# Graph network layer: node MLP, edge attention, aggregation by destination

A Trainium2 kernel in raw Bass, and a series of changes to it. Each change is traced through the code, then its result is given.

Edges lie as 128 rows of `C` columns, and `dst_ext` holds each row's destinations with one extra column on either side: column 0 for the edge before the row and column `C + 1` for the edge after it. The engines run separate programs in one block, ordered only by counted semaphores such as `s_idx`, `s_attr` and `s_setup`. After its memsets the vector engine compares neighbouring destinations into `down`; if any pair decreases, a branch on the vector engine and GpSimd ranks the edges, scatters them through DRAM and reloads them in order. The sync engine moves node rows in and out of `xm` for the node part, while GpSimd gathers node rows for the edges in `K` chunks of two batches. Segment maxima and sums are scanned along and across rows, and the pass `third` forms the messages, sums them per destination and has GpSimd scatter the results into `out`.

## The inputs

The reference program's inputs, by name, type and shape:

~~~text
x: float32 [100000, 32]
src: int32 [25000]
dst: int32 [25000]
edge_attr3_2x32: float32 [25000, 2, 32]
L0_gnn_W1: float32 [32, 32]
L0_gnn_b1: float32 [32]
L0_gnn_W2s: float32 [32, 64]
L0_gnn_b2s: float32 [64]
L0_gnn_W2d: float32 [32, 64]
L0_gnn_b2d: float32 [64]
L0_gnn_attn: float32 [1, 2, 32]
~~~

## The kernel

This version passes the check below. Parts that the changes do not touch are left out, as marked.

~~~python
import concourse.bass as bass
from concourse import mybir
from contextlib import ExitStack
def gnn_kernel(nc, x, src, dst, edge_attr, W1, b1, W2s, b2s, W2d, b2d, attn, out):
    fp32, bf16, i32 = mybir.dt.float32, mybir.dt.bfloat16, mybir.dt.int32
    ALU, ACT, AX = mybir.AluOpType, mybir.ActivationFunctionType, mybir.AxisListType
    ds = bass.ds
    N, F = x.shape
    E, H, _ = edge_attr.shape
    HF = H * F
    P = 128
    G = P // F
    EPS, SLOPE = 1e-5, 0.2
    C = -(-E // P)
    LASTROW = E - (P - 1) * C
    CC = 28
    K = C // CC
    assert C == K * CC
    NOWHERE = 2 * N
    COLS = (16, 12)
    OFF = (0, 16)
    UNITS = tuple([(c, min(2 * G, n - c)) for c in range(0, n, 2 * G)] for n in COLS)
    UPC = sum(len(u) for u in UNITS)
    BIG = 1.5e38
    WARM_UPS = 22
    SP_ = 2500
    SN = E // SP_
    KEY = 1 << 15
    assert SN * SP_ == E and P * C < KEY
    PN = 125
    NN = N // PN
    PA = 112
    U = 4 * G
    MU = NN // U // K
    MU0 = NN // U - (K - 1) * MU
    MN, MN0 = MU * U, MU0 * U
    assert NN == MN0 + (K - 1) * MN and MU <= MU0 and N == PN * NN
    MS = 4
    x_n = x.rearrange("(p n) f -> p n f", p=PN)
    out_n = out.rearrange("(p n) f -> p n f", p=PN)
    BIAS_STEPS = 9
    WEIGHT_DMAS = 16 * 7
    r_e = edge_attr.rearrange("e h f -> e (h f)")
    ctx = ExitStack()
    with ctx:
        def sb(name, shape, dt=fp32):
            return ctx.enter_context(nc.sbuf_tensor(name, shape, dt))
        def pb(name):
            return ctx.enter_context(nc.psum_tensor(name, [P, 512], fp32))
        def sem(name):
            return ctx.enter_context(nc.semaphore(name))
# ... lines 52 to 57 left out
        BIAS = {"b2s": (0, G * HF), "b2sd": (G * HF, 2 * G * HF), "b1": (2 * G * HF, 2 * G * HF + G * F)}
        NB = 2 * G * HF + G * F
        PARTS = (0, 32, 64)
# ... lines 61 to 111 left out
        stdm = sb("stdm", [P, MN0])
        rstdm = sb("rstdm", [P, MN0])
        htm = [sb(f"htm{j}", [P, 4 * PN]) for j in (0, 1)]
        fwd = sb("fwd", [P, H, C])
        full = sb("full", [P, H, C])
        prob = sb("prob", [P, H, C])
        bwd = sb("bwd", [P, H, C])
        alpha = [sb(f"alpha{b}", [P, H, COLS[b]]) for b in (0, 1)]
        left_max = sb("left_max", [F, P + 1])
        left_sum = sb("left_sum", [F, P + 1])
        right_max = sb("right_max", [F, P + 1])
        right_sum = sb("right_sum", [F, P + 1])
        carry = [sb(f"carry{r}", [P, 2, H]) for r in (0, 1)]
        flat2 = lambda v: v[:].rearrange("p a b -> p (a b)")
        down, real, keep, moved = (flat2(sqm)[:, i * C:(i + 1) * C] for i in range(4))
        others = flat2(base)[:, 0:SP_].bitcast(i32)
        others_key = flat2(base)[:, SP_:2 * SP_]
        others_no = flat2(sqm)[:, MN0 * F - SP_:]
        differ = flat2(xcm)[:, MN0 * F - SP_:]
        own_key, own_no = score[:, 0, :], score[:, 1, :]
        smaller, place = fwd[:, 0, :], fwd[:, 1, :]
        iota_i = flat2(prob)[:, 0:C].bitcast(i32)
        iota_o = flat2(xcm)[:, MN0 * F - SP_:].bitcast(i32)
        place_i = flat2(prob)[:, C:2 * C].bitcast(i32)
        col_place = sb("col_place", [P, 1], i32)
        col_src = sb("col_src", [P, 1], i32)
        col_dst = sb("col_dst", [P, 1], i32)
        col_attr = sb("col_attr", [P, HF])
        z = [xce[b][:].rearrange("p s c f -> p (s c f)").rearrange("p (c h f) -> p c h f", h=H, f=F) for b in (0, 1)]
        cont_f = [sb(f"cont_f{b}", [P, F, COLS[b]]) for b in (0, 1)]
        taken = {"xcm": 0, "sqm": 0}
        def reuse(a, b, name="xcm"):
            at = taken[name]
            taken[name] += a * b
            return flat2({"xcm": xcm, "sqm": sqm}[name])[:, at:at + a * b].rearrange("p (a b) -> p a b", b=b)
        msg = [reuse(F, COLS[b]) for b in (0, 1)]
        run = [reuse(F, COLS[b], "sqm") for b in (0, 1)]
# ... lines 149 to 160 left out
        ps_te = pb("ps_te")
        ps_en = pb("ps_en")
        ps_s = pb("ps_s")
        ps_b = pb("ps_b")
        ps_tm = pb("ps_tm")
        ps_om = [pb(f"ps_om{j}") for j in (0, 1)]
        ps_row = pb("ps_row")
        src_sorted = nc.dram_tensor("src_sorted", [P * C, 1], i32, kind="Internal").ap()
        dst_sorted = nc.dram_tensor("dst_sorted", [P * C, 1], i32, kind="Internal").ap()
        attr_sorted = nc.dram_tensor("attr_sorted", [P * C, HF], fp32, kind="Internal").ap()
        s_zero = sem("s_zero")
        s_pads = sem("s_pads")
        s_idx = sem("s_idx")
        s_w = sem("s_w")
        s_attr = sem("s_attr")
        s_ident = sem("s_ident")
        s_const = sem("s_const")
        s_blocks = sem("s_blocks")
        s_load = [sem(f"s_load{h}") for h in (0, 1)]
        s_store = [sem(f"s_store{h}") for h in (0, 1)]
        s_flag0 = sem("s_flag0")
        s_downs = sem("s_downs")
        s_down = sem("s_down")
        s_flag = sem("s_flag")
        s_iota = sem("s_iota")
        s_others = sem("s_others")
        s_prep = sem("s_prep")
# ... lines 188 to 266 left out
        def chunks(engine, body):
            body(0)
            with engine.Fori(1, K) as k:
                body(k)
        def chunks_and_last(engine, body):
            body(0)
            with engine.Fori(1, K - 1) as k:
                body(k)
            body(K - 1)
        def later(k):
            return not isinstance(k, int) or k > 0
        def part(m, h):
            first = isinstance(m, int) and m == 0
            units = range(MS) if h == 0 else range(MS, MU0 if first else MU)
            return units, 2 * m + h, 0 if first else (m - 1) * MU + MU0
        def is_last(k):
            return isinstance(k, int) and k == K - 1
        batches = [(b, i, c, n) for b in (0, 1) for i, (c, n) in enumerate(UNITS[b])]
        unit_no = {(b, i): q for q, (b, i, _, _) in enumerate(batches)}
        THIRD = ((1, 0), (0, COLS[1]))
        assert UNITS[1][0] == UNITS[0][0]
        unit_no3 = {}
        for b, _ in THIRD:
            for i in range(len(UNITS[b])):
                unit_no3[b, i] = len(unit_no3)
        def biased(which):
            c0, c1 = BIAS[which]
            return bias_parts[:, c0:c1]
        def unit_end(k, b):
            return UPC * k + unit_no[b, len(UNITS[b]) - 1] + 1
        block = ctx.enter_context(nc.Block())
        @block.sync
        def _(sp):
            sp.wait_ge(s_zero, 1)
            sp.dma_start(dst_ext[0:1, 1:C + 2], dst[0:C + 1].rearrange("(p c) -> p c", p=1)).then_inc(s_idx, 16)
            inner = bass.AP(tensor=dst.tensor, offset=dst.offset + C - 1, ap=[[C, P - 2], [1, C + 2]])
            sp.dma_start(dst_ext[1:P - 1, 0:C + 2], inner).then_inc(s_idx, 16)
            sp.dma_start(dst_ext[P - 1:P, 0:LASTROW + 1],
                         dst[(P - 1) * C - 1:E].rearrange("(p c) -> p c", p=1)).then_inc(s_idx, 16)
            def move(n0, u0, u1, out_of_x):
                for p0, p1 in ((0, PA), (PA, PN)):
                    here = xm[p0:p1, u0 * U:u1 * U, :]
                    if out_of_x:
                        sp.dma_start(here, x_n[p0:p1, ds(n0 + u0 * U, (u1 - u0) * U), :]).then_inc(s_load[u0 > 0], 16)
                    else:
                        sp.dma_start(out_n[p0:p1, ds(n0 + u0 * U, (u1 - u0) * U), :], here).then_inc(s_store[u0 > 0], 16)
            move(0, 0, MS, True)
            move(0, MS, MU0, True)
            sp.wait_ge(s_pads, 1)
            for p0, p1, c in ((0, PA, C), (PA, P - 1, C), (P - 1, P, LASTROW)):
                sp.dma_start(er[p0:p1, 0:c, :],
                             r_e[p0 * C:p0 * C + (p1 - p0 - 1) * C + c, :].rearrange("(p c) j -> p c j", c=c)
                             ).then_inc(s_attr, 16)
            def turn(m, n0, units, u_end, more=True):
                for h, (u0, u1) in enumerate(((0, MS), (MS, units))):
                    sp.wait_ge(s_done, u_end - units + u1)
                    move(n0, u0, u1, False)
                    if more:
                        sp.wait_ge(s_store[h], 32 * (m + 1))
                        move(n0 + units * U, u0, u1 if h == 0 else MU, True)
            turn(0, 0, MU0, MU0)
            with sp.Fori(1, K - 1) as m:
                turn(m, (m - 1) * MN + MN0, MU, m * MU + MU0)
            turn(K - 1, (K - 2) * MN + MN0, MU, (K - 1) * MU + MU0, more=False)
        @block.gpsimd
        def _(pool):
            nc.gpsimd.memset(ident[:], 0.0).then_inc(s_ident, 1)
            pool.wait_ge(s_ident, 1)
            nc.gpsimd.affine_select(out=ident[:], in_=ident[:], compare_op=ALU.not_equal, fill=1.0, base=0,
                                    pattern=[[-1, P]], channel_multiplier=1).then_inc(s_ident, 1)
            pool.wait_ge(s_flag, 1)
            flag = pool.value_load(unsorted[0:1, 0:1], min_val=0, max_val=1)
            with pool.If(flag != 0):
                nc.gpsimd.iota(iota_i, pattern=[[1, C]], base=0, channel_multiplier=C).then_inc(s_iota, 1)
                nc.gpsimd.iota(iota_o, pattern=[[1, SP_]], base=0, channel_multiplier=0).then_inc(s_iota, 1)
                with pool.Fori(0, SN) as j:
                    nc.gpsimd.dma_start(others, dst[ds(j * SP_, SP_)].rearrange("(a c) -> a c", a=1).to_broadcast([P, SP_])
                                        ).then_inc(s_others, 16)
                    pool.wait_ge(s_piece, j + 1)
                    pool.sem_inc(s_go, 1)
                with pool.Fori(0, C) as c:
                    pool.wait_ge(s_col, 4 * c + 4)
                    pool.sem_inc(s_go, 1)
                    for sorted_, col in ((src_sorted, col_src[:]), (dst_sorted, col_dst[:]), (attr_sorted, col_attr[:])):
                        nc.gpsimd.indirect_dma_start(sorted_, bass.IndirectOffsetOnAxis(ap=col_place[:], axis=0), col, None,
                                                     bounds_check=P * C - 1, oob_is_err=False).then_inc(s_colscat, 16)
                pool.wait_ge(s_colscat, 3 * 16 * C)
                rows_of = lambda v, w: v.rearrange("(p c) w -> p (c w)", p=P)
                nc.gpsimd.dma_start(src_idx[:, 0:C], rows_of(src_sorted, 1)).then_inc(s_reload, 16)
                nc.gpsimd.dma_start(flat2(er), rows_of(attr_sorted, HF)).then_inc(s_reload, 16)
                one = lambda a, b: dst_sorted[a:b, :].rearrange("(p c) w -> p (c w)", p=1)
                nc.gpsimd.dma_start(dst_ext[0:1, 1:C + 2], one(0, C + 1)).then_inc(s_reload, 16)
                nc.gpsimd.dma_start(dst_ext[P - 1:P, 0:C + 1], one((P - 1) * C - 1, P * C)).then_inc(s_reload, 16)
                nc.gpsimd.dma_start(dst_ext[1:P - 1, 0:C + 2],
                                    bass.AP(tensor=dst_sorted.tensor, offset=dst_sorted.offset + C - 1, ap=[[C, P - 2], [1, C + 2]])
                                    ).then_inc(s_reload, 16)
                pool.wait_ge(s_again, 2)
            def gather(k):
                for b in (0, 1):
                    pool.wait_ge(s_ring, 2 * k + b + 1)
                    if later(k):
                        pool.wait_ge(s_ecent, 2 * k + b - 1)
                        pool.wait_ge(s_kept, 2 * k + b - 1)
                    pool.sem_inc(s_begun, 1)
                    for j in range(COLS[b]):
                        for side, idx in ((0, idx_s[b]), (1, idx_d[b])):
                            nc.gpsimd.indirect_dma_start(
                                xe[b][:, side, j, :], None, x,
                                bass.IndirectOffsetOnAxis(ap=idx[:, j:j + 1], axis=0)).then_inc(s_gather[b], 16)
            chunks(pool, gather)
            for h in (0, 1):
                pool.wait_ge(s_store[h], 32 * K)
            def scatter(k):
                for place3, (b, _) in enumerate(THIRD):
                    pool.wait_ge(s_scidx, 2 * k + place3 + 1)
                    for i, (c, m) in enumerate(UNITS[b]):
                        pool.wait_ge(s_row, UPC * k + unit_no3[b, i] + 1)
                        pool.sem_inc(s_begun, 1)
                        for j in range(c, c + m):
                            nc.gpsimd.indirect_dma_start(
                                out, bass.IndirectOffsetOnAxis(ap=ring[b][:, j:j + 1], axis=0),
                                rows[b][:, j, :], None, bounds_check=N - 1, oob_is_err=False).then_inc(s_scat[b], 16)
            chunks(pool, scatter)
            pool.wait_ge(s_fixs, 1)
            nc.gpsimd.indirect_dma_start(
                out, bass.IndirectOffsetOnAxis(ap=fix_idx[:], axis=0), fix_rows[:], None,
                bounds_check=N - 1, oob_is_err=False).then_inc(s_fixed, 16)
            for b in (0, 1):
                pool.wait_ge(s_scat[b], 16 * COLS[b] * K)
            pool.wait_ge(s_fixed, 16)
        @block.scalar
        def _(act):
            act.wait_ge(s_zero, 1)
            act.dma_start(src_idx[0:P - 1, 0:C], src[0:(P - 1) * C].rearrange("(p c) -> p c", c=C)).then_inc(s_idx, 16)
            act.dma_start(src_idx[P - 1:P, 0:LASTROW], src[(P - 1) * C:E].rearrange("(p c) -> p c", p=1)).then_inc(s_idx, 16)
            act.wait_ge(s_zero, 2)
            nc.scalar.activation(er[96:P, LASTROW:C, :], zeros[96:P, :].rearrange("p (a j) -> p a j", a=1
# ... lines 404 to 408 left out
            for dest, v in ((bias[:, 0:G * HF], b2s), (b2d_row[:], b2d), (bias[:, 2 * G * HF:NB], b1)):
                m = v.shape[0]
                act.dma_start(dest, bass.AP(tensor=v.tensor, offset=v.offset, ap=[[0, P], [0, G], [1, m]])).then_inc(s_w, 16)
            act.dma_start(attn_all[:], attn.rearrange("a h f -> a (h f)").to_broadcast([P, HF])).then_inc(s_w, 16)
            act.wait_ge(s_const, 1)
            act.wait_ge(s_w, WEIGHT_DMAS)
# ... lines 415 to 419 left out
            def rows_of(buffer, units):
                return buffer[0:PN, units[0] * U:(units[-1] + 1) * U]
            def node_square(m, h):
                units, before, _ = part(m, h)
                act.wait_ge(s_mcent, before + 1)
                nc.scalar.activation(rows_of(sqm, units), rows_of(xcm, units), ACT.Square).then_inc(s_msq, 1)
            def node_sqrt(m, h):
                units, before, _ = part(m, h)
                act.wait_ge(s_mvar, before + 1)
                nc.scalar.activation(rows_of(stdm, units), rows_of(varm, units), ACT.Sqrt, scale=1.0 / F,
                                     bias=eps[0:PN, :]).then_inc(s_mstd, 1)
            def node_relu(m, h):
                units, _, u0 = part(m, h)
                for j in units:
                    act.wait_ge(s_tm, u0 + j + 1)
                    if not isinstance(u0, int) or u0 + j - 1 > 0:
                        act.wait_ge(s_om, u0 + j - (j > 0))
                    nc.scalar.activation(htm[j % 2][:], ps_tm[:, 0:4 * PN], ACT.Relu).then_inc(s_htm, 1)
            def edge_relu(k, b, i):
                c, n = UNITS[b][i]
                q = UPC * k + unit_no[b, i]
                act.wait_ge(s_te, q + 1)
                if later(k) or unit_no[b, i] > 1:
                    act.wait_ge(s_b, q - 1)
                nc.scalar.activation(hte[unit_no[b, i] % 2][:, 0:n * 2 * F], ps_te[:, 0:n * 2 * F], ACT.Relu).then_inc(s_hte, 1)
            def edge_small(k, b, i):
                c, n = UNITS[b][i]
                q = UPC * k + unit_no[b, i]
                act.wait_ge(s_s, q + 1)
                if later(k) or unit_no[b, i]:
                    act.wait_ge(s_leak, q)
                nc.scalar.activation(small_s[:, 0:n * HF], ps_s[:, 0:n * HF], ACT.Copy,
                                     scale=SLOPE).then_inc(s_small, 1)
# ... lines 453 to 482 left out
            def third(k):
                for place3, (b, off) in enumerate(THIRD):
                    t = 2 * k + place3 + 1
                    if later(k):
                        act.wait_ge(s_run, t - 2)
                    nc.scalar.activation(
                        cont_f[b][:, :, 1:COLS[b]],
                        cont[:, ds(k * CC + off + 1, COLS[b] - 1)].rearrange("p (a c) -> p a c", a=1).to_broadcast([P, F, COLS[b] - 1]),
                        ACT.Copy).then_inc(s_contf, 1)
                    act.wait_ge(s_z, t)
                    nc.scalar.activation(z[b], z[b], ACT.Exp).then_inc(s_ez, 1)
                    act.wait_ge(s_run, t)
                    nc.scalar.activation(run_t[b], run[b][:].rearrange("p f c -> p c f"), ACT.Copy).then_inc(s_runt, 1)
                    for i, (c, n) in enumerate(UNITS[b]):
                        q = UPC * k + unit_no3[b, i]
                        act.wait_ge(s_tu, q + 1)
                        if later(k) or unit_no3[b, i]:
                            act.wait_ge(s_ou, q)
                        nc.scalar.activation(ut[:, 0:n * F], ps_te[:, 0:n * F], ACT.Copy).then_inc(s_ut, 1)
            chunks(act, third)
        @block.tensor
        def _(pe):
            pe.wait_ge(s_downs, 1)
            nc.tensor.matmul(ps_row[0:1, 0:1], downs[:], ones_col[:], start=True, stop=True).then_inc(s_down, 1)
            pe.wait_ge(s_ident, 2)
            def node_units(m, h):
                units, before, u0 = part(m, h)
                pe.wait_ge(s_mnorm, before + 1)
                def transposes(j):
                    if not isinstance(u0, int) or u0 + j > 0:
                        pe.wait_ge(s_htm, u0 + j)
                    for g in range(4):
                        a = j * U + g * G
                        m = nc.tensor.transpose(ps_tm[:, g * PN:(g + 1) * PN],
                                                xcm[0:PN, a:a + G, :].rearrange("p a f -> p (a f)"),
                                                ident[0:PN, 0:PN])
                    m.then_inc(s_tm, 1)
# ... lines 520 to 540 left out
            def edge_transposes(k, b, i):
                c, n = UNITS[b][i]
                q = UPC * k + unit_no[b, i]
                if later(k) or unit_no[b, i]:
                    pe.wait_ge(s_hte, q)
                for g in range(n // G):
                    for side in (0, 1):
                        m = nc.tensor.transpose(ps_te[:, (2 * g + side) * P:(2 * g + side + 1) * P],
                                                xce[b][:, side, c + g * G:c + (g + 1) * G, :].rearrange("p c f -> p (c f)"), ident[:])
                m.then_inc(s_te, 1)
            def warm_up():
                for _ in range(WARM_UPS):
                    nc.tensor.matmul(ps_row[:, 0:G * HF], ones[:], biased("b2s"), start=True, stop=True)
# ... lines 554 to 571 left out
                        def products(ps, m, which, factors):
                            for g in range(n // G):
                                o = ps[:, g * G * m:(g + 1) * G * m]
                                nc.tensor.matmul(o, ones[:], biased(which), start=True, stop=False)
                                for f, (rows_t, w) in enumerate(factors):
                                    last_mm = nc.tensor.matmul(o, rows_t[g], w[:], start=False, stop=f == len(factors) - 1)
                            return last_mm
# ... lines 579 to 588 left out
            for r, (left, right) in enumerate(((left_max, right_max), (left_sum, right_sum))):
                pe.wait_ge(s_ends, 6 * r + 2)
                nc.tensor.transpose(ps_row[0:H, 0:P], fwd[:, :, C - 1], ident[:]).then_inc(s_rowt, 1)
                pe.wait_ge(s_ends, 6 * r + 4)
                nc.tensor.transpose(ps_en[0:H, 0:P], bwd[:, :, 0], ident[:]).then_inc(s_rowt, 1)
                pe.wait_ge(s_ends, 6 * r + 5)
                nc.tensor.transpose(ps_s[:, 0:H], left[0:H, 0:P], ident[0:H, 0:H])
                pe.wait_ge(s_ends, 6 * r + 6)
                nc.tensor.transpose(ps_s[:, H:2 * H], right[0:H, 1:P + 1], ident[0:H, 0:H]).then_inc(s_rowt, 1)
            def third(k):
                for place3, (b, _) in enumerate(THIRD):
                    pe.wait_ge(s_runt, 2 * k + place3 + 1)
                    for i, (c, n) in enumerate(UNITS[b]):
                        q = UPC * k + unit_no3[b, i]
                        again = later(k) or unit_no3[b, i]
                        if again:
                            pe.wait_ge(s_ut, q)
                        for g in range(n // G):
                            m = nc.tensor.transpose(ps_te[:, g * P:(g + 1) * P],
                                                    run_t[b][:, c + g * G:c + (g + 1) * G, :].rearrange("p c f -> p (c f)"),
                                                    ident[:])
                        m.then_inc(s_tu, 1)
                        pe.wait_ge(s_ut, q + 1)
                        if again:
                            pe.wait_ge(s_row, q)
                        for g in range(n // G):
                            m = nc.tensor.matmul(ps_b[:, g * G * F:(g + 1) * G * F], ut[:, g * P:(g + 1) * P],
                                                 w1_blocks[:], start=True, stop=True)
                        m.then_inc(s_ou, 1)
            chunks(pe, third)
            nc.tensor.transpose(ps_row[0:F, 0:P], run[0][:, :, COLS[0] - 1], ident[:]).then_inc(s_fixt, 1)
            pe.wait_ge(s_fix, 1)
            nc.tensor.transpose(ps_row[:, P:P + F], left_sum[:, 0:P], ident[0:F, 0:F]).then_inc(s_fixt, 1)
            pe.wait_ge(s_fix, 2)
            nc.tensor.transpose(ps_row[0:F, 2 * P:3 * P], fix_in[:], ident[:]).then_inc(s_fixt, 1)
            pe.wait_ge(s_fix, 3)
            nc.tensor.matmul(ps_row[:, 3 * P:3 * P + F], fix_t[:], w1_blocks[0:F, 0:F], start=True, stop=True).then_inc(s_fixt, 1)
        @block.vector
        def _(dve):
            V = nc.vector
            V.memset(src_idx[96:P, LASTROW:C], 0)
            V.memset(dst_ext[0:1, 0:1], NOWHERE)
            V.memset(dst_ext[96:P, LASTROW:C + 2], NOWHERE).then_inc(s_zero, 1)
            V.memset(zeros[:], 0.0).then_inc(s_zero, 1)
            V.memset(ones_col[:], 1.0)
# ... lines 634 to 638 left out
            for b in (0, 1):
                V.memset(cont_f[b][:, :, 0:1], 0.0)
            V.memset(closed_sum[:], 0.0)
            V.memset(left_max[:, 0:1], -BIG)
            V.memset(left_sum[:, 0:1], 0.0)
            V.memset(right_max[:, P:P + 1], -BIG)
            V.memset(right_sum[:, P:P + 1], 0.0)
            V.memset(ones[:], 1.0).then_inc(s_const, 1)
            def indices(k, b):
                c = k * CC + OFF[b]
                V.tensor_copy(idx_s[b][:], src_idx[:, ds(c, COLS[b])])
                return V.tensor_scalar(idx_d[b][:], dst_ext[:, ds(c + 1, COLS[b])], float(N - 1), None, ALU.min)
            dve.wait_ge(s_idx, 16 * 5)
            V.tensor_tensor(down[:], dst_ext[:, 1:C + 1], dst_ext[:, 2:C + 2], ALU.is_gt).then_inc(s_flag0, 1)
            dve.wait_ge(s_flag0, 1)
            V.reduce_sum(downs[:], down[:], AX.X).then_inc(s_downs, 1)
            for b in (0, 1):
                indices(0, b).then_inc(s_ring, 1)
            dve.wait_ge(s_down, 1)
            V.tensor_scalar(unsorted[:], ps_row[0:1, 0:1], 1.0, None, ALU.min).then_inc(s_flag, 1)
            dve.wait_ge(s_flag, 1)
            flag = dve.value_load(unsorted[0:1, 0:1], min_val=0, max_val=1)
            with dve.If(flag != 0):
                dve.wait_ge(s_attr, 48)
                dve.wait_ge(s_iota, 2)
                prep = (lambda: V.tensor_copy(own_no, iota_i),
                        lambda: V.tensor_copy(others_no, iota_o),
                        lambda: V.tensor_scalar(own_key, dst_ext[:, 1:C + 1], float(KEY), None, ALU.mult),
                        lambda: V.memset(place, 0.0),
                        lambda: V.tensor_scalar(smaller, dst_ext[:, 1:C + 1], float(N), None, ALU.is_ge),
                        lambda: V.scalar_tensor_tensor(place, own_no, -float(E), smaller, ALU.add, ALU.mult))
                for n, f in enumerate(prep):
                    f().then_inc(s_prep, 1)
                    dve.wait_ge(s_prep, n + 1)
                with V.Fori(0, SN) as j:
                    dve.wait_ge(s_others, 16 * j + 16)
                    V.tensor_scalar(others_key, others, float(KEY), None, ALU.mult).then_inc(s_prep, 1)
                    with V.Fori(0, C) as c:
                        dve.wait_ge(s_prep, len(prep) + 1 + 2 * j)
                        V.scalar_tensor_tensor(differ, others_key, own_key[:, ds(c, 1)], others_no,
                                               ALU.subtract, ALU.add).then_inc(s_differ, 1)
                        dve.wait_ge(s_differ, j * C + c + 1)
                        V.tensor_scalar(differ, differ, own_no[:, ds(c, 1)], None, ALU.is_lt, ALU.add,
                                        accum_out=smaller[:, ds(c, 1)]).then_inc(s_count, 1)
                        dve.wait_ge(s_count, j * C + c + 1)
                    V.tensor_tensor(place, place, smaller, ALU.add).then_inc(s_prep, 1)
                    dve.wait_ge(s_prep, len(prep) + 2 + 2 * j)
                    V.tensor_scalar(own_no, own_no, -float(SP_), None, ALU.add).then_inc(s_piece, 1)
                    dve.wait_ge(s_piece, j + 1)
                V.tensor_copy(place_i, place).then_inc(s_place, 1)
                dve.wait_ge(s_place, 1)
                with V.Fori(0, C) as c:
                    for to, of in ((col_place, place_i), (col_src, src_idx), (col_dst, dst_ext[:, 1:])):
                        V.tensor_copy(to[:], of[:, ds(c, 1)]).then_inc(s_col, 1)
                    V.tensor_copy(col_attr[:], er[:, ds(c, 1), :].rearrange("p a j -> p (a j)")).then_inc(s_col, 1)
                    dve.wait_ge(s_colscat, 48 * c + 48)
                dve.wait_ge(s_reload, 16 * 5)
                for b in (0, 1):
                    indices(0, b).then_inc(s_again, 1)
            count = [0]
            def step(ins):
                count[0] += 1
                ins.then_inc(s_setup, 1)
                dve.wait_ge(s_setup, count[0])
            step(V.tensor_copy(dst_f[:], dst_ext[:, 0:C + 2]))
            here = dst_f[:, 1:C + 1]
            step(V.tensor_scalar(real[:], here, float(N), None, ALU.is_lt))
            step(V.tensor_tensor(cont[:], here, dst_f[:, 0:C], ALU.is_equal))
            step(V.tensor_tensor(cnext[:], here, dst_f[:, 2:C + 2], ALU.is_equal))
            step(V.tensor_tensor(cont[:], cont[:], real[:], ALU.mult))
            step(V.tensor_tensor(cnext[:], cnext[:], real[:], ALU.mult))
            step(V.tensor_scalar(last[:], cnext[:], -1.0, 1.0, ALU.mult, ALU.add))
            step(V.tensor_tensor_scan(head[:], cont[:], cont[:], 1.0, ALU.mult, ALU.mult))
            step(V.tensor_tensor_scan(tail[:, ::-1], cnext[:, ::-1], cnext[:, ::-1], 1.0, ALU.mult, ALU.mult))
            V.tensor_copy(whole[:, 0, :], head[:, C - 1:C].to_broadcast([P, F])).then_inc(s_whole, 1)
            V.tensor_copy(whole[:, 1, :], tail[:, 0:1].to_broadcast([P, F])).then_inc(s_whole, 1)
            step(V.tensor_scalar(reset[:], cont[:], -1.0, BIG, ALU.add, ALU.mult))
            step(V.tensor_scalar(reset_next[:], cnext[:], -1.0, BIG, ALU.add, ALU.mult))
            step(V.tensor_scalar(reset_head[:], head[:], -1.0, BIG, ALU.add, ALU.mult))
            step(V.tensor_scalar(reset_tail[:], tail[:], -1.0, BIG, ALU.add, ALU.mult))
# ... lines 719 to 725 left out
            def over(v):
                return v.rearrange("p (a b) -> p a b", b=1).to_broadcast([*v.shape, F])
            def node_norm(m, h):
# ... lines 729 to 736 left out
                dve.wait_ge(s_msum, t)
                V.scalar_tensor_tensor(ac, over(total), -1.0 / F, a, ALU.mult, ALU.add).then_inc(s_mcent, 1)
                yield
                dve.wait_ge(s_msq, t)
# ... lines 741 to 744 left out
                dve.wait_ge(s_mrstd, t)
                V.tensor_tensor(ac, ac, over(rstd), ALU.mult).then_inc(s_mnorm, 1)
                yield
            def node_add(m, h, j):
                _, _, u0 = part(m, h)
                o = xm[0:PN, j * U:(j + 1) * U, :].rearrange("p a f -> p (a f)")
                dve.wait_ge(s_om, u0 + j + 1)
                V.tensor_tensor(o, ps_om[j % 2][0:PN, :], o, ALU.add).then_inc(s_done, 1)
            steps = [0]
            def split(ins):
                steps[0] += 1
                ins.then_inc(s_bias, 1)
                dve.wait_ge(s_bias, steps[0])
            dve.wait_ge(s_rowt, 1)
# ... lines 759 to 781 left out
            def edge_norm(k, b):
# ... lines 783 to 790 left out
                dve.wait_ge(s_esum, t)
                V.scalar_tensor_tensor(ac, over(sume[:, 0:2 * n]), -1.0 / F, a, ALU.mult, ALU.add).then_inc(s_ecent, 1)
                yield
                dve.wait_ge(s_esq, t)
# ... lines 795 to 798 left out
                dve.wait_ge(s_erstd, t)
                V.tensor_tensor(ac, ac, over(rstde[:, 0:2 * n]), ALU.mult).then_inc(s_enorm, 1)
                yield
            def edge_unit(k, b, i):
# ... lines 803 to 810 left out
                V.tensor_tensor(flat(er[:, cols, :]), ps_en[:, 0:m * HF], flat(er[:, cols, :]),
                                ALU.mult).then_inc(s_er, 1)
                dve.wait_ge(s_b, q + 1)
                dve.wait_ge(s_kept, 2 * k + b + 1)
                V.tensor_tensor(flat(base[:, cols, :]), ps_b[:, 0:m * F], flat(base[:, cols, :]), ALU.add).then_inc(s_base, 1)
            def edge_score(k, b, only_score=False):
                t, n = 2 * k + b + 1, COLS[b]
                cols = ds(k * CC + OFF[b], n)
                dve.wait_ge(s_base, unit_end(k, b))
                V.tensor_tensor(leak[b][:], leak[b][:], attn_all[:].rearrange("p (a j) -> p a j", a=1).to_broadcast([P, n, HF]),
                                ALU.mult).then_inc(s_watt, 1)
                if not only_score:
                    edge_max(k, b)
# ... lines 824 to 828 left out
            def edge_products(k, b):
                return er[:, ds(k * CC + OFF[b], COLS[b]), :].rearrange("p c (h f) -> p (c h) f", h=H)
            def edge_max(k, b):
                V.reduce_max(mxe[:, 0:H * COLS[b]], edge_products(k, b), AX.X).then_inc(s_mx, 1)
            def edge_shift(k, b):
                dve.wait_ge(s_mx, 2 * k + b + 1)
                rr = edge_products(k, b)
                V.tensor_tensor(rr, rr, over(mxe[:, 0:H * COLS[b]]), ALU.subtract).then_inc(s_shift, 1)
            def chunk(k):
                for b in (0, 1):
# ... lines 839 to 859 left out
            def less(h):
                dve.wait_ge(s_right, h + 1)
                V.tensor_tensor(prob[:, h, :], score[:, h, :], full[:, h, :], ALU.subtract).then_inc(s_less, 1)
            for r, (values, first, from_before, from_behind, from_left, from_right, row_flags, left, right, op, row_op) in enumerate((
# ... lines 864 to 883 left out
                                           ).then_inc(s_left, 1)
                dve.wait_ge(s_left, H * (r + 1))
                for h in range(H):
                    V.scalar_tensor_tensor(full[:, h, :], from_right[:], carry[r][:, 1, h:h + 1], full[:, h, :], op, row_op
                                           ).then_inc(s_right, 1)
                    if r == 0 and h > 0:
                        less(h - 1)
                if r == 0:
                    less(H - 1)
                    edge_max(K - 1, 1)
            dve.wait_ge(s_right, 2 * H)
            edge_shift(K - 1, 1)
            def third(k):
                for place3, (b, off) in enumerate(THIRD):
                    t = 2 * k + place3 + 1
                    n, m_before = COLS[b], COLS[1 - b]
                    cols = ds(k * CC + off, n)
                    e4 = z[b]
                    e3 = z[b].rearrange("p c h f -> p (c h) f")
                    V.tensor_scalar(alpha[b][:], full[:, :, cols], 1e-9, None, ALU.max).then_inc(s_floor, 1)
                    dve.wait_ge(s_floor, t)
                    V.reciprocal(alpha[b][:], alpha[b][:]).then_inc(s_recip, 1)
                    dve.wait_ge(s_recip, t)
                    V.tensor_tensor(alpha[b][:], alpha[b][:], prob[:, :, cols], ALU.mult).then_inc(s_alpha, 1)
                    dve.wait_ge(s_alpha, t)
                    V.tensor_tensor(e4, er[:, cols, :].rearrange("p c (h f) -> p c h f", h=H),
                                    alpha[b][:].rearrange("p h (c a) -> p c h a", a=1).to_broadcast([P, n, H, F]),
                                    ALU.mult).then_inc(s_z, 1)
                    dve.wait_ge(s_ez, t)
                    V.reduce_sum(esum[:, 0:H * n], e3, AX.X).then_inc(s_zsum, 1)
                    dve.wait_ge(s_zsum, t)
                    V.reciprocal(rsum[:, 0:H * n], esum[:, 0:H * n]).then_inc(s_zr, 1)
                    dve.wait_ge(s_zr, t)
                    V.tensor_tensor(e3, e3, rsum[:, 0:H * n].rearrange("p (a b) -> p a b", b=1).to_broadcast([P, H * n, F]),
                                    ALU.mult).then_inc(s_zn, 1)
                    dve.wait_ge(s_zn, t)
                    V.tensor_tensor(msg[b].rearrange("p f c -> p c f"), e4[:, :, 0, :], e4[:, :, 1, :],
                                    ALU.add).then_inc(s_msg, 1)
                    dve.wait_ge(s_msg, t)
                    V.scalar_tensor_tensor(msg[b][:, :, 0], run[1 - b][:, :, m_before - 1], cont[:, ds(k * CC + off, 1)],
                                           msg[b][:, :, 0], ALU.mult, ALU.add).then_inc(s_carried, 1)
                    dve.wait_ge(s_carried, t)
                    dve.wait_ge(s_contf, t)
                    V.tensor_tensor_scan(run[b][:].rearrange("p f c -> p (f c)"), cont_f[b][:].rearrange("p f c -> p (f c)"),
                                         msg[b].rearrange("p f c -> p (f c)"), 0.0, ALU.mult, ALU.add).then_inc(s_run, 1)
                    dve.wait_ge(s_run, t)
                    cl = closed[:, 0:F * n].rearrange("p (f c) -> p f c", c=n)
                    V.tensor_tensor(cl, run[b][:], close[:, cols].rearrange("p (a c) -> p a c", a=1).to_broadcast([P, F, n]),
                                    ALU.mult).then_inc(s_cl, 1)
                    dve.wait_ge(s_cl, t)
                    V.reduce_sum(closed_part[:], cl, AX.X).then_inc(s_cls, 1)
                    dve.wait_ge(s_cls, t)
                    V.tensor_tensor(closed_sum[:], closed_sum[:], closed_part[:], ALU.add).then_inc(s_fsum, 1)
                    if later(k):
                        dve.wait_ge(s_scat[b], 16 * n * k)
                    V.tensor_copy(ring[b][:], scat_idx[:, cols]).then_inc(s_scidx, 1)
                    for i, (c, m) in enumerate(UNITS[b]):
                        dve.wait_ge(s_ou, UPC * k + unit_no3[b, i] + 1)
                        V.tensor_tensor(rows[b][:, c:c + m, :], ps_b[:, 0:m * F].rearrange("p (c f) -> p c f", f=F),
                                        base[:, ds(k * CC + off + c, m), :], ALU.add).then_inc(s_row, 1)
            chunks(V, third)
            dve.wait_ge(s_fixt, 1)
            V.tensor_tensor_scan(left_sum[:, 1:P + 1], whole_row[:, 0, :], ps_row[0:F, 0:P], 0.0, ALU.mult, ALU.add).then_inc(s_fix, 1)
            dve.wait_ge(s_fixt, 2)
            dve.wait_ge(s_fsum, 2 * K)
            V.tensor_tensor(fix_in[:], ps_row[:, P:P + F], closed_sum[:], ALU.add).then_inc(s_fix, 1)
            dve.wait_ge(s_fixt, 3)
            V.tensor_copy(fix_t[:], ps_row[0:F, 2 * P:3 * P]).then_inc(s_fix, 1)
            dve.wait_ge(s_fixt, 4)
            V.tensor_tensor(fix_rows[:], ps_row[:, 3 * P:3 * P + F], base[:, 0, :], ALU.add).then_inc(s_fixs, 1)
_INS = ["x", "src", "dst", "edge_attr3_2x32", "L0_gnn_W1", "L0_gnn_b1", "L0_gnn_W2s", "L0_gnn_b2s",
        "L0_gnn_W2d", "L0_gnn_b2d", "L0_gnn_attn"]
def kernel(**inputs):
# ... lines 957 to 962 left out
    for name in _INS:
        a = _np.ascontiguousarray(inputs[name])
        arrays[f"in_{name}_dram"] = a
        args.append(nc.dram_tensor(f"in_{name}_dram", a.shape, _mybir.dt.from_np(a.dtype), kind="ExternalInput").ap())
    shape = inputs["x"].shape
    out = nc.dram_tensor("out_0_dram", shape, _mybir.dt.float32, kind="ExternalOutput").ap()
# ... lines 969 to 972 left out
~~~

## The check

Each version is built for the chip and then run in the instruction-level simulator with its race detector on. The run must end, and the outputs must be finite and agree with the reference within bounds. A version can fail by a data race (a PSUM bank conflict among them), a semaphore race, a deadlock, NaN or inf, wrong values, a read of memory that it has not written, or a refusal by the build. The simulator fills memory that was never written with NaN and refuses most reads of bytes that still belong to an earlier tile.

## Change 1, to the kernel above

~~~diff
--- before.py
+++ after.py
@@ -170,6 +170,7 @@
         attr_sorted = nc.dram_tensor("attr_sorted", [P * C, HF], fp32, kind="Internal").ap()
         s_zero = sem("s_zero")
         s_pads = sem("s_pads")
+        s_before = sem("s_before")
         s_idx = sem("s_idx")
         s_w = sem("s_w")
         s_attr = sem("s_attr")
@@ -298,11 +299,11 @@
         @block.sync
         def _(sp):
             sp.wait_ge(s_zero, 1)
-            sp.dma_start(dst_ext[0:1, 1:C + 2], dst[0:C + 1].rearrange("(p c) -> p c", p=1)).then_inc(s_idx, 16)
-            inner = bass.AP(tensor=dst.tensor, offset=dst.offset + C - 1, ap=[[C, P - 2], [1, C + 2]])
-            sp.dma_start(dst_ext[1:P - 1, 0:C + 2], inner).then_inc(s_idx, 16)
-            sp.dma_start(dst_ext[P - 1:P, 0:LASTROW + 1],
-                         dst[(P - 1) * C - 1:E].rearrange("(p c) -> p c", p=1)).then_inc(s_idx, 16)
+            sp.dma_start(dst_ext[0:P - 1, 1:C + 2], bass.AP(tensor=dst.tensor, offset=dst.offset, ap=[[C, P - 1], [1, C + 1]])
+                         ).then_inc(s_idx, 16)
+            sp.dma_start(dst_ext[P - 1:P, 1:LASTROW + 1], dst[(P - 1) * C:E].rearrange("(p c) -> p c", p=1)).then_inc(s_idx, 16)
+            sp.dma_start(dst_ext[1:P, 0:1], bass.AP(tensor=dst.tensor, offset=dst.offset + C - 1, ap=[[C, P - 1], [1, 1]]),
+                         allow_slow_non_contiguous=True).then_inc(s_before, 16)
             def move(n0, u0, u1, out_of_x):
                 for p0, p1 in ((0, PA), (PA, PN)):
                     here = xm[p0:p1, u0 * U:u1 * U, :]
@@ -648,7 +649,7 @@
                 c = k * CC + OFF[b]
                 V.tensor_copy(idx_s[b][:], src_idx[:, ds(c, COLS[b])])
                 return V.tensor_scalar(idx_d[b][:], dst_ext[:, ds(c + 1, COLS[b])], float(N - 1), None, ALU.min)
-            dve.wait_ge(s_idx, 16 * 5)
+            dve.wait_ge(s_idx, 16 * 4)
             V.tensor_tensor(down[:], dst_ext[:, 1:C + 1], dst_ext[:, 2:C + 2], ALU.is_gt).then_inc(s_flag0, 1)
             dve.wait_ge(s_flag0, 1)
             V.reduce_sum(downs[:], down[:], AX.X).then_inc(s_downs, 1)
@@ -700,6 +701,7 @@
                 count[0] += 1
                 ins.then_inc(s_setup, 1)
                 dve.wait_ge(s_setup, count[0])
+            dve.wait_ge(s_before, 16)
             step(V.tensor_copy(dst_f[:], dst_ext[:, 0:C + 2]))
             here = dst_f[:, 1:C + 1]
             step(V.tensor_scalar(real[:], here, float(N), None, ALU.is_lt))
~~~

The change regroups the three `dst_ext` loads, counts the column 0 load on a new semaphore `s_before`, and waits for it before the copy into `dst_f`. Two things are to be checked: whether four transfers on `s_idx` cover all that `down` and `indices` read, and whether every access to column 0 of `dst_ext`, the reload DMAs included, is ordered after the load that `s_before` counts.

On `s_idx` the sync engine counts two DMAs, columns 1 to `C + 1` of rows 0 to `P - 2` and columns 1 to `LASTROW` of row `P - 1`; the scalar engine counts two into `src_idx`. That makes 4 x 16 = 64, so the wait needs all four. `down` and `indices` read `dst_ext` from column 1 on. The tails of row `P - 1` in both buffers come from memsets finished before `s_zero`, which both issuers await.

The `s_before` load writes column 0 of rows 1 to 127; row 0 keeps its memset. The copy into `dst_f` reads the column behind `dve.wait_ge(s_before, 16)`, the full count, and reads inside the branch start at column 1. The reloads follow `pool.wait_ge(s_col, 4 * c + 4)`, whose increments follow `dve.wait_ge(s_attr, 48)`. By the Trainium skill, "DMA: Bandwidth & Descriptors", 127 partitions put the load on the lowest-numbered DMA engine, which every sync DMA uses, and an increment lands after that engine's earlier writes. The `er` loads are issued later, so 48 on `s_attr` means column 0 has landed.

Verdict: it passes the check.

Result: the version passed the check.

## Change 2, on top of change 1

This one passes the check and is taken as given; a later change starts from it.

~~~diff
--- before.py
+++ after.py
@@ -23,10 +23,10 @@
     UPC = sum(len(u) for u in UNITS)
     BIG = 1.5e38
     WARM_UPS = 22
-    SP_ = 2500
-    SN = E // SP_
+    PIECE = 2500
+    PIECES = E // PIECE
     KEY = 1 << 15
-    assert SN * SP_ == E and P * C < KEY
+    assert PIECES * PIECE == E and P * C < KEY
     PN = 125
     NN = N // PN
     PA = 112
@@ -124,14 +124,14 @@
         carry = [sb(f"carry{r}", [P, 2, H]) for r in (0, 1)]
         flat2 = lambda v: v[:].rearrange("p a b -> p (a b)")
         down, real, keep, moved = (flat2(sqm)[:, i * C:(i + 1) * C] for i in range(4))
-        others = flat2(base)[:, 0:SP_].bitcast(i32)
-        others_key = flat2(base)[:, SP_:2 * SP_]
-        others_no = flat2(sqm)[:, MN0 * F - SP_:]
-        differ = flat2(xcm)[:, MN0 * F - SP_:]
+        others = flat2(base)[:, 0:PIECE].bitcast(i32)
+        others_key = flat2(base)[:, PIECE:2 * PIECE]
+        others_no = flat2(sqm)[:, MN0 * F - PIECE:]
+        differ = flat2(xcm)[:, MN0 * F - PIECE:]
         own_key, own_no = score[:, 0, :], score[:, 1, :]
         smaller, place = fwd[:, 0, :], fwd[:, 1, :]
         iota_i = flat2(prob)[:, 0:C].bitcast(i32)
-        iota_o = flat2(xcm)[:, MN0 * F - SP_:].bitcast(i32)
+        iota_o = flat2(xcm)[:, MN0 * F - PIECE:].bitcast(i32)
         place_i = flat2(prob)[:, C:2 * C].bitcast(i32)
         col_place = sb("col_place", [P, 1], i32)
         col_src = sb("col_src", [P, 1], i32)
@@ -339,9 +339,9 @@
             flag = pool.value_load(unsorted[0:1, 0:1], min_val=0, max_val=1)
             with pool.If(flag != 0):
                 nc.gpsimd.iota(iota_i, pattern=[[1, C]], base=0, channel_multiplier=C).then_inc(s_iota, 1)
-                nc.gpsimd.iota(iota_o, pattern=[[1, SP_]], base=0, channel_multiplier=0).then_inc(s_iota, 1)
-                with pool.Fori(0, SN) as j:
-                    nc.gpsimd.dma_start(others, dst[ds(j * SP_, SP_)].rearrange("(a c) -> a c", a=1).to_broadcast([P, SP_])
+                nc.gpsimd.iota(iota_o, pattern=[[1, PIECE]], base=0, channel_multiplier=0).then_inc(s_iota, 1)
+                with pool.Fori(0, PIECES) as j:
+                    nc.gpsimd.dma_start(others, dst[ds(j * PIECE, PIECE)].rearrange("(a c) -> a c", a=1).to_broadcast([P, PIECE])
                                         ).then_inc(s_others, 16)
                     pool.wait_ge(s_piece, j + 1)
                     pool.sem_inc(s_go, 1)
@@ -352,6 +352,7 @@
                         nc.gpsimd.indirect_dma_start(sorted_, bass.IndirectOffsetOnAxis(ap=col_place[:], axis=0), col, None,
                                                      bounds_check=P * C - 1, oob_is_err=False).then_inc(s_colscat, 16)
                 pool.wait_ge(s_colscat, 3 * 16 * C)
+                pool.wait_ge(s_before, 16)
                 rows_of = lambda v, w: v.rearrange("(p c) w -> p (c w)", p=P)
                 nc.gpsimd.dma_start(src_idx[:, 0:C], rows_of(src_sorted, 1)).then_inc(s_reload, 16)
                 nc.gpsimd.dma_start(flat2(er), rows_of(attr_sorted, HF)).then_inc(s_reload, 16)
@@ -671,7 +672,7 @@
                 for n, f in enumerate(prep):
                     f().then_inc(s_prep, 1)
                     dve.wait_ge(s_prep, n + 1)
-                with V.Fori(0, SN) as j:
+                with V.Fori(0, PIECES) as j:
                     dve.wait_ge(s_others, 16 * j + 16)
                     V.tensor_scalar(others_key, others, float(KEY), None, ALU.mult).then_inc(s_prep, 1)
                     with V.Fori(0, C) as c:
@@ -684,7 +685,7 @@
                         dve.wait_ge(s_count, j * C + c + 1)
                     V.tensor_tensor(place, place, smaller, ALU.add).then_inc(s_prep, 1)
                     dve.wait_ge(s_prep, len(prep) + 2 + 2 * j)
-                    V.tensor_scalar(own_no, own_no, -float(SP_), None, ALU.add).then_inc(s_piece, 1)
+                    V.tensor_scalar(own_no, own_no, -float(PIECE), None, ALU.add).then_inc(s_piece, 1)
                     dve.wait_ge(s_piece, j + 1)
                 V.tensor_copy(place_i, place).then_inc(s_place, 1)
                 dve.wait_ge(s_place, 1)
@@ -895,6 +896,7 @@
                     edge_max(K - 1, 1)
             dve.wait_ge(s_right, 2 * H)
             edge_shift(K - 1, 1)
+            dve.wait_ge(s_shift, 2 * K)
             def third(k):
                 for place3, (b, off) in enumerate(THIRD):
                     t = 2 * k + place3 + 1
~~~

## Change 3, on top of change 2

~~~diff
--- before.py
+++ after.py
@@ -663,20 +663,22 @@
             with dve.If(flag != 0):
                 dve.wait_ge(s_attr, 48)
                 dve.wait_ge(s_iota, 2)
-                prep = (lambda: V.tensor_copy(own_no, iota_i),
-                        lambda: V.tensor_copy(others_no, iota_o),
-                        lambda: V.tensor_scalar(own_key, dst_ext[:, 1:C + 1], float(KEY), None, ALU.mult),
-                        lambda: V.memset(place, 0.0),
-                        lambda: V.tensor_scalar(smaller, dst_ext[:, 1:C + 1], float(N), None, ALU.is_ge),
-                        lambda: V.scalar_tensor_tensor(place, own_no, -float(E), smaller, ALU.add, ALU.mult))
-                for n, f in enumerate(prep):
-                    f().then_inc(s_prep, 1)
-                    dve.wait_ge(s_prep, n + 1)
+                prepared = [0]
+                def prepare(ins):
+                    prepared[0] += 1
+                    ins.then_inc(s_prep, 1)
+                    dve.wait_ge(s_prep, prepared[0])
+                prepare(V.tensor_copy(own_no, iota_i))
+                prepare(V.tensor_copy(others_no, iota_o))
+                prepare(V.tensor_scalar(own_key, dst_ext[:, 1:C + 1], float(KEY), None, ALU.mult))
+                prepare(V.tensor_scalar(smaller, dst_ext[:, 1:C + 1], float(N), None, ALU.is_ge))
+                prepare(V.scalar_tensor_tensor(place, own_no, -float(E), smaller, ALU.add, ALU.mult))
+                PREPARED = prepared[0]
                 with V.Fori(0, PIECES) as j:
                     dve.wait_ge(s_others, 16 * j + 16)
                     V.tensor_scalar(others_key, others, float(KEY), None, ALU.mult).then_inc(s_prep, 1)
                     with V.Fori(0, C) as c:
-                        dve.wait_ge(s_prep, len(prep) + 1 + 2 * j)
+                        dve.wait_ge(s_prep, PREPARED + 1 + 2 * j)
                         V.scalar_tensor_tensor(differ, others_key, own_key[:, ds(c, 1)], others_no,
                                                ALU.subtract, ALU.add).then_inc(s_differ, 1)
                         dve.wait_ge(s_differ, j * C + c + 1)
@@ -684,7 +686,7 @@
                                         accum_out=smaller[:, ds(c, 1)]).then_inc(s_count, 1)
                         dve.wait_ge(s_count, j * C + c + 1)
                     V.tensor_tensor(place, place, smaller, ALU.add).then_inc(s_prep, 1)
-                    dve.wait_ge(s_prep, len(prep) + 2 + 2 * j)
+                    dve.wait_ge(s_prep, PREPARED + 2 + 2 * j)
                     V.tensor_scalar(own_no, own_no, -float(PIECE), None, ALU.add).then_inc(s_piece, 1)
                     dve.wait_ge(s_piece, j + 1)
                 V.tensor_copy(place_i, place).then_inc(s_place, 1)
~~~

The change replaces the `prep` tuple and its loop with a `prepare` helper, drops the memset of `place`, and counts the steps in `PREPARED`. Two things are to be checked: whether `scalar_tensor_tensor` writes all of `place` without reading its earlier contents, and whether the waits at `PREPARED + 1 + 2 * j` and `PREPARED + 2 + 2 * j` match the increments made on `s_prep`.

`V.scalar_tensor_tensor(place, own_no, -float(E), smaller, ALU.add, ALU.mult)` takes `own_no` and `smaller` as inputs and `place` as output only. It writes (`own_no` - `E`) * `smaller` for every element, and `place` is `fwd[:, 1, :]`, the same 128 rows of `C` columns as its inputs. No element keeps an earlier value, so the dropped memset fed nothing. Both inputs are complete by then, because each `prepare` call ends in `dve.wait_ge(s_prep, prepared[0])`. The later `V.tensor_tensor(place, place, smaller, ALU.add)` comes behind the fifth such wait and reads written data.

Five `prepare` calls bring `s_prep` to 5, and `PREPARED` is the Python number 5. Trip `j` of the piece loop adds one increment with `others_key`, giving 6 + 2j, and one with the addition to `place`, giving 7 + 2j. The inner wait asks for `PREPARED + 1 + 2 * j`, which is 6 + 2j, and the outer one for 7 + 2j: 6 and 7 on trip 0, 8 and 9 on trip 1. Each wait equals the count its own producer makes, so none passes early and none stays unmet.

Verdict: it passes the check.

Result: the version passed the check.

## Change 4, on top of change 1

~~~diff
--- before.py
+++ after.py
@@ -701,7 +701,6 @@
                 count[0] += 1
                 ins.then_inc(s_setup, 1)
                 dve.wait_ge(s_setup, count[0])
-            dve.wait_ge(s_before, 16)
             step(V.tensor_copy(dst_f[:], dst_ext[:, 0:C + 2]))
             here = dst_f[:, 1:C + 1]
             step(V.tensor_scalar(real[:], here, float(N), None, ALU.is_lt))
~~~

The change removes the vector engine's wait on `s_before` ahead of the copy of `dst_ext` into `dst_f`. Two things are to be checked: whether the waits that the vector engine still passes before that copy cover the DMA into `dst_ext[1:P, 0:1]`, and whether the first column of `cont`, which compares `here` with `dst_f[:, 0:C]`, is computed from loaded values.

Four DMAs count on `s_idx`, two into `dst_ext` from column 1 on and two into `src_idx`, and their 64 is what `dve.wait_ge(s_idx, 16 * 4)` asks for. The load of `dst_ext[1:P, 0:1]` counts on `s_before` alone. It is issued behind both other `dst_ext` loads, and their increments are ordered after earlier writes only, so they say nothing about it. The waits on `s_flag0`, `s_down` and `s_flag` count the compare, the matmul over `downs` and the clamp into `unsorted`, all computed from column 1 on. For sorted `dst` the flag is 0, `dve.If(flag != 0)` skips its waits, and the vector engine reaches `step(V.tensor_copy(dst_f[:], dst_ext[:, 0:C + 2]))` with that load unawaited.

This copy reads column 0 of all rows. The early memset of that column covers row 0 only, so rows 1 to 127 depend on the load. `cont` compares `here` with `dst_f[:, 0:C]`, and its first column decides whether a row continues the row before it. The copy's read of `dst_ext` and the DMA's write are unordered, a data race that can break segments at 127 row borders.

Verdict: it fails with a data race.

Result: the version failed with a data race.

~~~text
RaceCondition: Single-core race (core 0)
READ(dst_ext) without proper synchronization with prior op WRITE(dst_ext) that updates s_before to 16, but this READ only waited on s_before >= 0. The prior op is SDMA packets on HWDGE queue of SP (qSPDynamicHW) engines 0 (#2 on engine 0).
Prior Instruction I-55 :  SP DMACopy out=[dt.int32@dst_ext_set+198:[[198, 127], [1, 1]]] in=[dt.int32@in_dst_dram_set+195:[[196, 127], [1, 1]]] queue=qSPDynamicHW mode=Copy oob_is_err=True cce_op=AluOpType.bypass single_packet=False ant_dge_precooked=True  update:S[s_before]+=16
Current Instruction I-2112 : DVE TensorCopy out=[dt.float32@dst_f_set:[[198, 128], [1, 198]]] in=[dt.int32@dst_ext_set:[[198, 128], [1, 198]]]  update:S[s_setup]++1
~~~
